# A change to a kernel

A Trainium2 kernel in raw Bass. Each change is traced through the code before it is run; then its result is given, and at the end why.

## The inputs

The reference program's inputs, by name, type and shape:

~~~text
L0_attn_a_x: float32 [8, 512, 256]
L0_attn_a_Wq: float32 [512, 256]
L0_attn_a_Wkv_down: float32 [64, 256]
L0_attn_a_Wk_up: float32 [512, 64]
L0_attn_a_Wv_up: float32 [512, 64]
L0_attn_a_Wo: float32 [256, 512]
L0_attn_b_w_qkv: float32 [256, 768]
L0_attn_b_b_qkv: float32 [768]
L0_attn_b_w_out: float32 [256, 256]
L0_attn_b_b_out: float32 [256]
L0_ffn_wqkv: float32 [2, 256, 1536]
L0_ffn_q_scale: float32 [2, 64]
L0_ffn_k_scale: float32 [2, 64]
L0_ffn_wo: float32 [2, 512, 256]
L0_ffn_ln_g: float32 [2, 256]
L0_ffn_ln_b: float32 [2, 256]
L0_ffn_w1: float32 [2, 256, 1364]
L0_ffn_b1: float32 [2, 1364]
L0_ffn_w2: float32 [2, 682, 256]
L0_ffn_b2: float32 [2, 256]
~~~

## The kernel

This version passes the check below. Parts that the changes do not touch are left out, as marked.

~~~python
from contextlib import ExitStack
import numpy as np
import concourse.bass as bass
from concourse import mybir
F32 = mybir.dt.float32
ALU = mybir.AluOpType
ACT = mybir.ActivationFunctionType
AX = mybir.AxisListType.X
P = 128
SEQS, TOKENS, DIM = 8, 512, 256
TILES = TOKENS // P
FC = DIM // P
HEADS, HD = 8, 64
INNER = HEADS * HD
PAIRS = HEADS // 2
RANK = 64
BHEADS, BHD, BROW = 16, 16, 32
GROUPS = BHEADS * BROW // P
HID = int(DIM * 4 * 2 / 3)
HC = -(-HID // P)
# ... lines 21 to 24 left out
DEN_MIN, DEN_MAX = 1e-12, 2.0 ** 62
MASKED = -1e30
LOW = 3e38
EXP_TABLES = "natural_log_exp_and_others"
PLAN = [("a", 0), ("f", 0), ("f", 1), ("b", 0), ("f", 0), ("f", 1)]
UNITS = len(PLAN) * SEQS
BSTEPS = GROUPS * 4 * 2
def stage_of(u):
    return PLAN[u // SEQS][0]
def depth_of(u):
    return PLAN[u // SEQS][1]
STEPS = {"a": 2 * HEADS, "f": HEADS, "b": BSTEPS}
# ... lines 37 to 39 left out
    slots, before, last = {}, {}, {}
    n_prob = 0
    for n, (u, k) in enumerate(ATT):
        ring = 4 if stage_of(u) == "b" else 3
# ... lines 44 to 46 left out
        before[u, k] = {kind: last.get(name) for kind, name in names.items()}
# ... lines 48 to 50 left out
SLOTS, BEFORE = ring_slots()
# ... lines 52 to 66 stand in the diff
        return 2.8 if i % 2 else 0.0
    if kind in B_COST and st == "b":
        return B_COST[kind][0] + B_COST[kind][1] * (i % 4 + 1)
    if kind in ("bden", "bdot"):
# ... lines 71 to 75 left out
    if kind in by_stage:
        return by_stage[kind][st]
# ... lines 78 to 91 stand in the diff
    return max([v for v in range(u) if stage_of(v) != "f" or depth_of(v) == 0], default=-1)
def parts_of(u):
    st, n, b = stage_of(u), u // SEQS, u % SEQS
    steps, out = STEPS[st], []
    final = (lambda k, i=0: (k, u, i))
    def put(kind, i, due, *follows):
        out.append((kind, i, due, [f for f in follows if f is not None]))
# ... lines 99 to 104 left out
    def used(v):
        return ("mix", v, STEPS[stage_of(v)] - 1) if v >= 0 else None
    h = u - 1.0
    if b == 0:
        old = u - 1
        put("load_in", 0, h, *([] if n == 0 else [("qk", old, 3), ("vv", old, 1)] if PLAN[n - 1][0] == "f" else
                               [("aq", old, 1), ("ak", old, 1), ("av", old, 1)] if PLAN[n - 1][0] == "a" else [("row", old, 3)]))
        if st == "f":
            v = old if PLAN[n - 1][0] != "b" else old - SEQS
            put("load_rot", 0, h, ("ak", v, 1), ("av", v, 1), ("sin", v, 3), ("cos", v, 3), ("nrm_h", old, 0))
# ... lines 115 to 126 stand in the diff
        if st == "f":
# ... lines 128 to 134 stand in the diff
    put("xt_c", 0, h + .02, final("xt"), ("qk", u - 1, 3), ("vv", u - 1, 1), ("aq", u - 1, 1), ("lat", u - 1, 0),
# ... lines 136 to 177 left out
    for k in range(steps):
# ... lines 179 to 185 stand in the diff
            if k % 8 == 0:
# ... lines 187 to 201 left out
        else:
# ... lines 203 to 206 left out
            put("low", k, at, final("score", k | 1), *scaled, *(turned if st == "f" else []))
# ... lines 208 to 213 stand in the diff
        put("pt_a", k, at + 2 / steps, final("turn_a", k), *mixed)
# ... lines 215 to 229 stand in the diff
    put("bn_f", 0, u + 1, final("res"), ("nrm_f", max(v for v in range(-1, u) if v < 0 or stage_of(v) == "f"), 0))
# ... lines 231 to 236 left out
    put("xt2_c", 0, u + 1.2, final("xt2"), ("up_h", u - 1, 2), ("load_up", n * SEQS, 0))
# ... lines 238 to 244 stand in the diff
        put("hid", i, u + 1.6 + .1 * i, final("up_h", i), final("gelu"))
# ... lines 246 to 252 left out
            put("store", 0, u + 2, final("back"))
# ... lines 254 to 261 stand in the diff
    parts, queues = {}, {}
    for u in range(UNITS):
        for kind, i, due, follows in parts_of(u):
            parts[kind, u, i] = (due, follows)
            queues.setdefault(kind, []).append((kind, u, i))
    heads = {kind: 0 for kind in queues}
# ... lines 268 to 274 stand in the diff
            at = 0.0
            for f in parts[part][1]:
                if f in parts:
                    if f not in end:
                        return None
# ... lines 280 to 286 stand in the diff
                            return None
                        at = max(at, end[f] - cost(kind, u, i))
            ready[part] = at
# ... lines 290 to 304 stand in the diff
                at = max(end[r] for r in last) + HOP
            if best is None or at < best[0]:
                best = (at, f"{ring}{k}")
        return best
    left = len(parts)
    while left:
        pick = None
        for e in free_at:
            able = []
            for kind in queues:
# ... lines 315 to 318 left out
                if at is None:
# ... lines 320 to 326 stand in the diff
                able.append((max(at, free_at[e]), parts[part][0], part, where))
# ... lines 328 to 332 left out
        start, due, part, where = pick
        kind, u, i = part
# ... lines 335 to 339 left out
        free_at[e] = stop
# ... lines 341 to 347 stand in the diff
    return order, place, before, queues
ORDER, PLACE, HELD, QUEUES = ordered()
NTH = {part: k + 1 for kind in QUEUES for k, part in enumerate(QUEUES[kind])}
def nth(kind, u, i=0):
    return NTH.get((kind, u, i), 0)
# ... lines 353 to 356 left out
        self.eng, self.seen = eng, {}
    def wait_ge(self, sem, value):
        if value > self.seen.get(id(sem), 0):
            self.seen[id(sem)] = value
            self.eng.wait_ge(sem, value)
class Signals:
# ... lines 363 to 369 stand in the diff
    stack = ExitStack()
    with stack:
        def sb(name, *shape):
            return stack.enter_context(nc.sbuf_tensor(name, [P, *shape], F32))
        S = {name: stack.enter_context(nc.semaphore("s_" + name)) for name in SEMS}
        S_X = [stack.enter_context(nc.semaphore(f"s_x{b}")) for b in range(SEQS)]
        S_SAVED = [stack.enter_context(nc.semaphore(f"s_saved{b}")) for b in range(SEQS)]
        resid = sb("resid", SEQS, TILES, DIM)
# ... lines 378 to 381 left out
        w_down = sb("w_down", HC, DIM)
        rot = sb("rot", 4, TILES, HD)
        qk_scale = sb("qk_scale", 2, HD)
# ... lines 385 to 395 stand in the diff
        v = [sb(f"v{s}", TILES, TOKENS) for s in range(2)]
        o_t = sb("o_t", PAIRS, TOKENS)
# ... lines 398 to 400 left out
        shifted = sb("shifted", TILES, P)
        hid = sb("hid", HC, TOKENS)
        raw = [sb(f"raw{s}", 2 * INNER) for s in range(2)]
# ... lines 404 to 407 left out
        ss = [sb(f"ss{s}", 2, 16) for s in range(2)]
# ... lines 409 to 411 left out
        st = {f"st{i}": sb(f"st{i}", 16) for i in range(4)}
        prob = {f"prob{i}": sb(f"prob{i}", 2 * TOKENS) for i in range(3)}
        prob_t = {f"pt{i}": sb(f"pt{i}", 2 * TOKENS) for i in range(2)}
# ... lines 415 to 418 left out
        b_inv = [x_t2[:, :, :].rearrange("p c n -> p (c n)"), x_n2[:, :, :].rearrange("p t f -> p (t f)"),
# ... lines 420 to 433 stand in the diff
        def resid_ready(gate, u):
# ... lines 435 to 449 left out
        def psum_read(pe, part):
# ... lines 451 to 478 left out
            elif kind == "up_h":
                pe.wait_ge(S["hid"], nth("hid", u, i))
            elif kind == "proj":
# ... lines 482 to 491 stand in the diff
                pe.wait_ge(S["low"], low_count(u, i))
# ... lines 493 to 496 left out
        def prob_free(gate, u, i):
            if BEFORE[u, i]["prob"]:
                gate.wait_ge(S["turn_a"], nth("turn_a", *BEFORE[u, i]["prob"]))
                gate.wait_ge(S["turn_b"], nth("turn_b", *BEFORE[u, i]["prob"]))
# ... lines 501 to 507 stand in the diff
            if BEFORE[u, i]["pt"]:
                gate.wait_ge(S["mix"], nth("mix", *paired(*BEFORE[u, i]["pt"])))
        def att_done(gate, u):
            if u >= 0:
                gate.wait_ge(S["mix"], nth("mix", u, STEPS[stage_of(u)] - 1))
# ... lines 513 to 540 left out
        def tensor_program(eng):
            pe = Gate(eng)
            def mm(out, lhsT, rhs, start, stop):
# ... lines 544 to 554 stand in the diff
                    if stage_of(u) == "f" and depth_of(u):
# ... lines 556 to 628 left out
# ... lines 629 to 636 stand in the diff
                elif kind == "score" and stage_of(u) == "f":
                    pe.wait_ge(S["q_c"], nth("q_c", u, TILES - 1))
# ... lines 639 to 659 left out
                elif kind in ("bden", "bdot"):
# ... lines 661 to 663 left out
                    for k in range(2):
                        r = 32 * (2 * (i // 4 % 2) + k)
                        rows = slice(r, r + BHD + (2 if kind == "bden" else 0))
# ... lines 667 to 672 stand in the diff
                        pe.wait_ge(S["wt_b"], nth("inv", u, i))
# ... lines 674 to 681 left out
                    elif stage_of(u) == "a":
                        for kb in (0, 1) if first else (2, 3):
# ... lines 684 to 698 stand in the diff
                    pt = prob_t[SLOTS[u, i]["pt"]]
                    if stage_of(u) == "f":
                        pe.wait_ge(S["v_c"], nth("v_c", u, 1))
                        for kb in range(TILES):
                            w = P * min(2, TILES - kb)
                            for j in (0, 1):
                                h = i - 1 + j
                                pt = prob_t[SLOTS[u, h]["pt"]]
                                last = mm(o_ps[64 * j:64 * j + 64, P * kb:P * kb + w], v[s][:, kb, h * HD:(h + 1) * HD],
# ... lines 708 to 714 stand in the diff
                            for j in (0, 1):
                                h = 2 * (i // 4) + j
                                pt = prob_t[SLOTS[u, i - 1 + j]["pt"]]
                                last = mm(o_ps[64 * j:64 * j + 64, 256 * half:256 * half + 256],
                                          v[s][:, kb, h * HD:(h + 1) * HD], pt[:, kb * 256:kb * 256 + 256],
# ... lines 720 to 737 stand in the diff
                                  w_out[:, c * DIM:(c + 1) * DIM], c == 0, c == PAIRS - 1)
                    last.then_inc(S["proj"], 1)
# ... lines 740 to 765 left out
        def scalar_program(eng):
            act = Gate(eng)
            table = [None]
            def exp_tables():
                if table[0] != "exp":
                    table[0] = "exp"
                    eng.preload_act_table_set(EXP_TABLES)
            for part in ORDER["ACT"]:
# ... lines 774 to 820 left out
                elif kind == "bsq":
# ... lines 822 to 828 left out
                    eng.activation(v[s][:, i, :].rearrange("p (h e) -> p h e", e=BROW)[:, :, 0:BHD],
                                   row[:, 2 * DIM:3 * DIM].rearrange("p (h e) -> p h e", e=BHD), ACT.Copy
                                   ).then_inc(S["bv"], 1)
# ... lines 832 to 842 stand in the diff
                    act.wait_ge(S["bdot"], o)
# ... lines 844 to 879 left out
                elif kind == "exp":
                    pr, sm = prob[SLOTS[u, i]["prob"]], st[SLOTS[u, i]["st"]]
                    w = P * (i % 4 + 1)
# ... lines 883 to 904 stand in the diff
                    eng.activation(hid[:, 0:HC - 1, :], hid[:, 0:HC - 1, :], ACT.Gelu)
                    eng.activation(hid[0:HLAST, HC - 1, :], hid[0:HLAST, HC - 1, :], ACT.Gelu).then_inc(S["gelu"], 1)
        @block.vector
        def vector_program(eng):
# ... lines 909 to 915 left out
            for part in ORDER["DVE"]:
# ... lines 917 to 956 left out
                    eng.tensor_reduce(small, heads(sq[:, :]), AX, ALU.add).then_inc(S["ss"], 1)
# ... lines 958 to 963 left out
                    eng.tensor_tensor(out[:, :], out[:, :], sines[(o - 1) % 2][:, :], ALU.add).then_inc(S["add"], 1)
# ... lines 965 to 990 left out
                elif kind == "bss":
# ... lines 992 to 998 left out
                    last.then_inc(S["bss"], 1)
# ... lines 1000 to 1006 stand in the diff
# ... lines 1007 to 1013 left out
                elif kind == "bmul":
# ... lines 1015 to 1028 left out
                    dve.wait_ge(S["bmax"], o)
                    eng.tensor_scalar(sm[:, 0:2], sm[:, 8:10], -1.0, None, ALU.mult).then_inc(S["bmul"], 1)
# ... lines 1031 to 1037 stand in the diff
                    for t in range(TILES):
# ... lines 1039 to 1041 left out
                elif kind == "low" and stage_of(u) == "a":
# ... lines 1043 to 1045 left out
                    eng.tensor_reduce(sm[:, 0:2], wide[PLACE["score", u, i]][:, :].rearrange("p (t n) -> p t n", t=2), AX,
# ... lines 1047 to 1053 stand in the diff
                        pr = prob[SLOTS[u, i]["prob"]]
                        eng.reciprocal(sm[:, 4:6], sm[:, 2:4]).then_inc(S["inv"], 1)
# ... lines 1056 to 1077 stand in the diff
                    if stage_of(u) == "b":
                        dve.wait_ge(S["bias_b"], nth("bias_b", u))
                    eng.tensor_tensor(dst, wide[PLACE["proj", u, 0]][:, :], dst, ALU.add).then_inc(S["res"], 1)
                elif kind == "bn_f":
                    dve.wait_ge(S["res"], nth("res", u))
# ... lines 1083 to 1089 stand in the diff
                    last.then_inc(S["bn_f"], 1)
                    dve.wait_ge(S["bn_f"], 2 * o - 1)
# ... lines 1092 to 1143 left out
                    eng.tensor_tensor(dst, wide[PLACE["down", u, 0]][:, :], dst, ALU.add).then_inc(S["res2"], 1)
        @block.gpsimd
        def gpsimd_program(eng):
# ... lines 1147 to 1152 left out
            for part in ORDER["POOL"]:
# ... lines 1154 to 1156 left out
                if kind == "rstd_h":
                    pool.wait_ge(S["var_h"], o)
                    eng.tensor_tensor(stat_h[:, 96:96 + TILES], stat_h[:, 80:80 + TILES], minus_half[:, 0:TILES], ALU.pow
# ... lines 1160 to 1167 stand in the diff
                    ones = lambda a, at: a.rearrange("p g (c e) -> p (g c) e", e=BROW)[:, :, at:at + 1]
# ... lines 1169 to 1181 left out
                elif kind == "pad_out":
                    pool.wait_ge(S["proj"], nth("proj", u - 1, TILES - 1))
# ... lines 1184 to 1190 stand in the diff
                    pool.wait_ge(S["rot"], f_count(n))
                    pool.wait_ge(S["add"], o - 2)
# ... lines 1193 to 1220 left out
                    eng.tensor_tensor(den, den, inv, ALU.mult).then_inc(S["bclose"], 1)
                elif kind == "wt":
                    pr, sm = prob[SLOTS[u, i]["prob"]], st[SLOTS[u, i]["st"]]
                    pool.wait_ge(S["inv"], o)
                    if stage_of(u) == "f":
# ... lines 1226 to 1238 stand in the diff
                    eng.tensor_tensor(stat_f[:, 96:96 + TILES], stat_f[:, 80:80 + TILES], minus_half[:, 0:TILES], ALU.pow
# ... lines 1240 to 1252 left out
        def sync_program(eng):
            sp = Gate(eng)
            def dma(dst, src):
                return eng.dma_start(dst, src, allow_slow_non_contiguous=True)
# ... lines 1257 to 1260 left out
            dma(resid[:, 0], d["x"][0].rearrange("(t p) f -> p t f", p=P)).then_inc(S_X[0], 16)
# ... lines 1262 to 1269 stand in the diff
                what, depth = PLAN[n]
# ... lines 1271 to 1290 left out
                elif kind == "load_out":
# ... lines 1292 to 1295 left out
                    elif what == "b":
                        sp.wait_ge(S["pad_out"], nth("pad_out", u))
                        for j in range(4):
# ... lines 1299 to 1304 stand in the diff
                    if PLAN[n - 1][0] == "a":
# ... lines 1306 to 1314 left out
                elif kind == "load_up":
                    if depth:
                        sp.wait_ge(S["down"], nth("down", u - 1, TILES - 1))
                        sp.wait_ge(S["hid"], nth("hid", u - 1, HC // 2 - 1))
                        sp.wait_ge(S["bias"], nth("bias", u - 1))
# ... lines 1320 to 1326 stand in the diff
                    for side in range(2):
# ... lines 1328 to 1339 left out
                elif kind == "moved":
# ... lines 1341 to 1347 stand in the diff
                    sp.wait_ge(S["back"], o_before(part))
# ... lines 1349 to 1356 left out
def constants():
# ... lines 1358 to 1364 left out
    scale = base[None, :].astype(np.float64) ** power[:, None].astype(np.float64)
    scale = np.concatenate([scale, scale], axis=-1)
    cos, sin = np.cos(freqs.astype(np.float64)), np.sin(freqs.astype(np.float64))
# ... lines 1368 to 1371 left out
    own = np.where(j > i, MASKED, 0.0)
    previous = np.where(j < i, MASKED, 0.0)
# ... lines 1374 to 1380 stand in the diff
    from concourse.bass_utils import run_bass_kernel_spmd
# ... lines 1382 to 1396 left out
    d["kept"] = nc.dram_tensor("kept", (SEQS, P, TILES * DIM), F32).ap()
# ... lines 1398 to 1400 left out
~~~

## The check

Each version is built for the chip and then run in the instruction-level simulator with its race detector on. The run must end, and the outputs must be finite and agree with the reference within bounds. A version can fail by a data race, a semaphore race, a deadlock, NaN or inf, wrong values, a read of memory that it has not written, or a refusal by the build. The simulator fills memory that was never written with NaN and refuses most reads of bytes that still belong to an earlier tile. The race detector takes semaphore waits and drains, with what follows from them, as order. Queue order serves between TensorE's matmuls and transposes, except in the row-tile case below; on another engine it does not order a compute instruction's write after an earlier compute instruction's read, whatever the distance. It also counts as data races, when nothing orders them, two engines on one PSUM bank and 32-partition quadrant, reads included; two matmuls from different row tiles of one tiling mode into one bank and quadrant; and two Pool instructions in which different Q7 cores both read or both write the same 16 partitions, the cores being counted from each operand's start partition. A wait on an engine's compute instruction covers its earlier compute instructions. Most reads of SBUF or PSUM bytes last written under another tensor's name are refused, padding included.

## Change 1, to the kernel above

~~~diff
--- before.py
+++ after.py
@@ -52,15 +52,15 @@
 ENGINE = {}
 for _e, _kinds in {
         "PE": "xt qk vv spread aq lat ak av bqkv bk bq score bden bdot turn_a turn_b mix proj xt2 up_g up_h down",
-        "ACT": "xt_c raw v_c q_c aq_c lat_c av_c bsq bk_c bq_c bnum bguess exp pt_a out gelu",
-        "DVE": "bn_h nrm_h cos ss join k_c ak_c row bss bclip bmul low inv pt_b res bn_f bn_f2 nrm_f xt2_c gate hid res2",
+        "ACT": "xt_c raw v_c q_c aq_c lat_c av_c bsq bk_c bq_c bnum bguess exp pt_a out olog gelu",
+        "DVE": "bn_h nrm_h cos ss join k_c ak_c row bss bclip bmul low inv pt_b keep_a keep_b out_b res bn_f bn_f2 nrm_f xt2_c gate hid res2",
         "POOL": "rstd_h sin rn brow bias_b bclose wt rstd_f bias back rot pad_out pad_down pad_v",
         "SP": "load_in load_out load_rot load_up kept moved back_in store"}.items():
     for _k in _kinds.split():
         ENGINE[_k] = _e
-B_COST = {"bclip": (0.15, 0.27), "bnum": (0.1, 0.27), "bguess": (0.25, 0.54), "bclose": (0.2, 0.6), "bmul": (0.4, 0.55),
-          "exp": (0.7, 0.3), "inv": (0.8, 0.0), "wt": (0.3, 0.6), "turn_a": (0.05, 0.14), "turn_b": (0.05, 0.14),
-          "pt_a": (0.12, 0.135), "pt_b": (0.12, 0.135), "mix": (0.1, 0.25)}
+B_COST = {"bclip": (0.15, 0.27), "bnum": (0.1, 0.27), "bguess": (0.25, 0.54), "bclose": (0.2, 0.6), "bmul": (0.6, 0.55),
+          "exp": (0.25, 0.26), "turn_a": (0.05, 0.14), "turn_b": (0.05, 0.14), "keep_a": (0.1, 0.135),
+          "keep_b": (0.1, 0.135), "mix": (0.1, 0.5)}
 def cost(kind, u, i):
     st = stage_of(u)
     if kind in ("score", "mix") and st != "b":
@@ -78,14 +78,14 @@
     flat = {"xt": 1.2, "qk": 3.6, "vv": 3.6, "spread": 1.2, "aq": 3.6, "lat": 1.8, "ak": 1.8, "av": 1.8, "bqkv": 2.7,
             "bk": 0.6, "bq": 0.6, "proj": 1.9, "xt2": 1.2, "up_g": 3.6, "up_h": 3.6, "down": 2.8,
             "xt_c": 1.3, "raw": 2.2, "v_c": 1.1, "q_c": 0.7, "aq_c": 1.1, "lat_c": 0.6, "av_c": 1.1, "bsq": 1.3,
-            "bk_c": 0.65, "bq_c": 0.65, "out": 0.7,
+            "bk_c": 0.65, "bq_c": 0.65, "out": 0.7, "olog": 1.3, "out_b": 2.1,
             "gelu": 5.6, "bn_h": 2.4, "nrm_h": 1.3, "cos": 1.4, "ss": 1.5, "join": 2.7, "k_c": 0.65, "ak_c": 1.25,
             "row": 1.1, "bss": 0.9, "res": 1.3,
             "bn_f": 1.0, "bn_f2": 1.8, "nrm_f": 1.9, "xt2_c": 1.4, "gate": 1.5, "hid": 1.6, "res2": 1.3,
             "rstd_h": 1.2, "sin": 3.4, "rn": 3.4, "brow": 3.0, "bias_b": 2.5,
             "rstd_f": 1.2, "bias": 2.5, "back": 2.5, "rot": 4.0, "pad_out": 1.0, "pad_down": 0.3, "pad_v": 4.0}
     return flat.get(kind, 0.2)
-LANDING = {"load_in": 9.0, "load_out": 6.0, "load_rot": 6.0, "load_up": 12.0, "kept": 5.0, "moved": 2.6, "back_in": 4.0}
+LANDING = {"load_in": 9.0, "load_out": 6.0, "load_rot": 6.0, "load_up": 12.0, "kept": 5.0, "moved": 3.2, "back_in": 4.0}
 def paired(u, k):
     return (u, k if stage_of(u) == "b" else k | 1)
 def normed_before(u):
@@ -115,12 +115,12 @@
             put("rot", 0, h, final("load_rot"))
         if st == "b":
             put("pad_out", 0, u, ("proj", old, 3))
-        put("load_out", 0, u, ("proj", old, 3), final("pad_out"))
+        put("load_out", 0, u, ("proj", old, 3), final("pad_out"), ("bias", old, 0) if st == "b" else None)
         if st == "f":
             if depth_of(u) == 0:
-                put("pad_down", 0, u, used(old) if u > SEQS else None)
+                put("pad_down", 0, u, ("out_b", old, PAIRS - 1))
             put("load_up", 0, u, ("down", old, 3), ("hid", old, 2), ("bias", old, 0), final("pad_down"),
-                used(old) if depth_of(u) == 0 and u > SEQS else None)
+                ("out_b", old, PAIRS - 1))
     if st != "f" or depth_of(u) == 0:
         put("bn_h", 0, h, made(), ("nrm_h", normed_before(u), 0))
         put("rstd_h", 0, h, final("bn_h"))
@@ -128,7 +128,7 @@
             put("kept", 0, h, made())
         put("nrm_h", 0, h, final("rstd_h"), final("kept"), ("xt", u - 1, 0), ("spread", u - 1, 3))
         if st == "b":
-            put("bias_b", 0, u, final("nrm_h"))
+            put("bias_b", 0, u, final("nrm_h"), ("load_out", n * SEQS, 0))
             if b < 2:
                 put("pad_v", 0, h, used(u - 2), used(u - 1) if u % SEQS == 0 else None)
     put("xt", 0, h + .02, final("nrm_h"), made())
@@ -179,7 +179,7 @@
         old = BEFORE[u, k]
         at = u + k / steps
         turned = [("turn_a", *old["prob"]), ("turn_b", *old["prob"])] if old["prob"] else []
-        scaled = [("wt", *old["st"]), ("inv", *old["st"])] if old["st"] else []
+        scaled = [("wt", *old["st"]), ("inv", *old["st"]), ("exp", *old["st"])] if old["st"] else []
         mixed = [("mix", *paired(*old["pt"]))] if old["pt"] else []
         if st == "b":
             g = k // 8
@@ -208,6 +208,16 @@
             late = 0.0
         at += late
         put("exp", k, at + 1 / steps, final("bmul" if st == "b" else "low", k), *turned)
+        if st == "b":
+            clear = [("out", u - 1, PAIRS - 1)] if b == 0 else []
+            for side in "ab":
+                put("turn_" + side, k, at + 2 / steps, final("exp", k), *clear)
+                put("keep_" + side, k, at + 2 / steps, final("turn_" + side, k), *mixed)
+            put("mix", k, at + 3 / steps, final("keep_a", k), final("keep_b", k), final("bsq", 3), ("proj", u - 1, 3))
+            if k % 8 == 7:
+                put("olog", k // 8, at + 3 / steps, final("mix", k), ("down", u - 1, 3), ("nrm_f", u - 1, 0))
+                put("out_b", k // 8, at + 3 / steps, final("olog", k // 8), ("proj", u - 1, 3))
+            continue
         put("inv", k, at + 1 / steps, final("exp", k))
         put("wt", k, at + 1 / steps, final("inv", k))
         put("turn_a", k, at + 2 / steps, final("wt", k), final("inv", k))
@@ -215,15 +225,17 @@
         put("turn_b", k, at + 2 / steps, final("wt", k), final("inv", k))
         put("pt_b", k, at + 2 / steps, final("turn_b", k), *mixed)
         per = PER_OUT[st]
-        v_ready = {"a": final("av_c", 1), "f": final("v_c", 1), "b": final("bsq", 3)}[st]
+        v_ready = {"a": final("av_c", 1), "f": final("v_c", 1)}[st]
         first = k // per - 1
         o_free = ("out", u, first) if first >= 0 else (("out", u - 1, PAIRS - 1) if u else None)
-        pair_first = [final("pt_a", k - 1), final("pt_b", k - 1)] if st != "b" and k % 2 else []
+        pair_first = [final("pt_a", k - 1), final("pt_b", k - 1)] if k % 2 else []
+        pair_first += [("keep_a", u - 1, BSTEPS - 1), ("keep_b", u - 1, BSTEPS - 1)]
         put("mix", k, at + 3 / steps, final("pt_a", k), final("pt_b", k), v_ready, o_free, *pair_first)
         if k % per == per - 1:
             put("out", k // per, at + 3 / steps, final("mix", k), ("proj", u - 1, 3))
     for i in range(TILES):
-        put("proj", i, u + 1, final("out", PAIRS - 1), ("load_out", n * SEQS, 0))
+        put("proj", i, u + 1, final("out_b" if st == "b" else "out", PAIRS - 1),
+            ("load_out", n * SEQS, 0))
     put("res", 0, u + 1, final("proj", 3), final("bias_b"))
     if st != "f":
         return out
@@ -238,7 +250,7 @@
     for i in range(HC // 2):
         put("up_g", i, u + 1.2 + .12 * i, final("xt2_c"))
         put("gate", i, u + 1.2 + .12 * i, final("up_g", i), ("down", u - 1, 3), ("bden", u - 1, BSTEPS - 1), ("bdot", u - 1, BSTEPS - 1),
-            ("bmul", u - 1, BSTEPS - 1))
+            ("bmul", u - 1, BSTEPS - 1), ("out_b", u - 1, PAIRS - 1))
     put("gelu", 0, u + 1.5, final("gate", HC // 2 - 1))
     for i in range(HC // 2):
         put("up_h", i, u + 1.6 + .1 * i, final("xt2_c"), final("gate", HC // 2 - 1))
@@ -254,8 +266,10 @@
     return out
 READERS = {"xt": ["xt_c"], "qk": ["raw"], "vv": ["v_c"], "spread": ["q_c", "k_c"], "aq": ["aq_c"], "lat": ["lat_c"],
            "ak": ["ak_c"], "av": ["av_c"], "bqkv": ["row"], "bk": ["bk_c"], "bq": ["bq_c"], "bden": ["bclip"],
-           "bdot": ["bnum"], "score": ["low", "exp"], "turn_a": ["pt_a"], "turn_b": ["pt_b"], "xt2": ["xt2_c"],
+           "bdot": ["bnum"], "score": ["low", "exp"], "turn_a": ["pt_a", "keep_a"], "turn_b": ["pt_b", "keep_b"], "mix": ["out_b"], "xt2": ["xt2_c"],
            "up_g": ["gate"], "up_h": ["hid"], "proj": ["res"], "down": ["res2"]}
+def first_of(kind, u, i):
+    return 0 if kind in ("proj", "down") else i - i % 8 if kind == "mix" else i
 NARROW = ("bk", "bq", "turn_a", "turn_b")
 HOP = 0.2
 def ordered():
@@ -268,7 +282,7 @@
     free_at = {e: 0.0 for e in ("PE", "ACT", "DVE", "POOL", "SP")}
     order = {e: [] for e in free_at}
     end, place, before = {}, {}, {}
-    rings = {"wide": [None] * 3, "narrow": [None]}
+    rings = {"wide": [None] * 3, "narrow": [None] * 2}
     ready = {}
     def ready_at(part):
         if part not in ready:
@@ -280,7 +294,7 @@
                     same = ENGINE[f[0]] == ENGINE[part[0]]
                     at = max(at, end[f] + (0.06 if same else HOP))
             kind, u, i = part
-            for r in READERS.get(kind, ()):
+            for r in READERS.get(kind, ()) if kind != "mix" else ():
                 for f in parts.get((r, u, i), (0, ()))[1]:
                     if f in parts and f[0] != kind and f[0] not in READERS[kind]:
                         if f not in end:
@@ -290,15 +304,17 @@
         return ready[part]
     def buffer_at(part):
         kind, u, i = part
-        if kind in ("proj", "down") and i:
-            return 0.0, place[kind, u, 0]
+        if first_of(kind, u, i) != i:
+            return 0.0, place[kind, u, first_of(kind, u, i)]
         ring = "narrow" if kind in NARROW else "wide"
         best = None
         for k, holder in enumerate(rings[ring]):
+            if ring == "narrow" and k and stage_of(u) != "b":
+                continue
             at = 0.0
             if holder is not None:
                 hk, hu, hi = holder
-                last = [(r, hu, 0 if hk in ("proj", "down") else hi) for r in READERS[hk]]
+                last = [(r, hu, hi // 8 if hk == "mix" else 0 if hk in ("proj", "down") else hi) for r in READERS[hk]]
                 last = [r for r in last if r in parts]
                 if any(r not in end for r in last):
                     continue
@@ -320,7 +336,8 @@
                     continue
                 where = None
                 if e == "PE":
-                    got = buffer_at(part) if kind in READERS else (0.0, None)
+                    held = kind in READERS and (kind != "mix" or stage_of(part[1]) == "b")
+                    got = buffer_at(part) if held else (0.0, None)
                     if got is None:
                         continue
                     at, where = max(at, got[0]), got[1]
@@ -341,7 +358,7 @@
         end[part] = stop + LANDING.get(kind, 0.0)
         if where is not None:
             ring, k = where.rstrip("0123456789"), int(where[-1])
-            if not (kind in ("proj", "down") and i):
+            if first_of(kind, u, i) == i:
                 before[part] = rings[ring][k]
                 rings[ring][k] = part
             place[part] = where
@@ -363,7 +380,7 @@
     pass
 SEMS = ("const zero bn_h var_h rstd_h nrm_h xt xt_c qk raw sq sin cos ss clip rn add join spread q_c k_c vv v_c "
         "aq aq_c lat lat_c ak ak_c av av_c bqkv row bsq bv bss brow bk bk_c bq bq_c bias_b "
-        "score bden bdot low inv exp wt wt_b bclip bnum bln bguess bclose binv bmax bmul bsum turn_a turn_b pt_a pt_b mix out "
+        "score bden bdot low inv exp wt wt_b bclip bnum bln bguess bclose binv bmax bmul turn_a turn_b pt_a pt_b keep_a keep_b mix out olog oexp osum out_b "
         "proj res moved bn_f bn_f2 var_f rstd_f nrm_f bias xt2 xt2_c up_g gate gelu up_h hid down res2 back_in back store "
         "load_in load_out load_small load_up load_down load_rot rot pad_v pad_out pad_down").split()
 def build(nc, d):
@@ -385,11 +402,10 @@
         ln_gb = sb("ln_gb", 2, FC)
         bias_up = sb("bias_up", 2 * HC)
         bias_row = sb("bias_row", DIM)
-        bias_b = sb("bias_b", DIM)
         ident = sb("ident", P)
         local_mask = sb("local_mask", 2 * P)
         causal_floor = sb("causal_floor", P)
-        causal_ones = sb("causal_ones", P)
+        causal_keep = sb("causal_keep", TOKENS)
         minus_half = sb("minus_half", 16)
         q_t = [sb(f"q_t{s}", PAIRS, TOKENS) for s in range(2)]
         k_t = [sb(f"k_t{s}", PAIRS, TOKENS) for s in range(2)]
@@ -420,14 +436,17 @@
                  b_hid[:, 2048:3072]]
         q_rows = [b_hid[:, 512 * i:512 * i + 512] for i in range(2)]
         k_rows = [b_hid[:, 1024 + 512 * i:1536 + 512 * i] for i in range(2)]
+        b_weight = shifted[:, :, :].rearrange("p t n -> p (t n)")
+        b_sum = w_down[:, :, :].rearrange("p c n -> p (c n)")[:, 1024:1536]
         qkv_bias = w_in[:, 2304:2304 + 3 * DIM]
         wide = {f"wide{i}": stack.enter_context(nc.psum_tensor(f"wide{i}", [P, 1024], F32)) for i in range(3)}
         o_ps = stack.enter_context(nc.psum_tensor("o_ps", [P, 512], F32))
         turn_ps = stack.enter_context(nc.psum_tensor("turn_ps", [P, 512], F32))
+        narrow = {"narrow0": turn_ps, "narrow1": o_ps}
         def rows4(a, t, lo, n):
             return a[:, :, t * P:(t + 1) * P].rearrange("p g (h e) -> p g h e", e=BROW)[:, :, :, lo:lo + n]
         def load_count(n, of):
-            per = {"load_in": {"a": 4, "f": 1, "b": 2}, "load_out": {"a": 1, "f": 1, "b": 4}}[of]
+            per = {"load_in": {"a": 4, "f": 1, "b": 2}, "load_out": {"a": 1, "f": 1, "b": 5}}[of]
             return 16 * sum(per[PLAN[k][0]] for k in range(n + 1))
         def f_count(n):
             return sum(PLAN[k][0] == "f" for k in range(n + 1))
@@ -482,10 +501,15 @@
                 pe.wait_ge(S["res"], nth("res", u))
             elif kind == "down":
                 pe.wait_ge(S["res2"], nth("res2", u))
+            elif kind in ("turn_a", "turn_b") and stage_of(u) == "b":
+                side = kind[-1]
+                pe.wait_ge(S["keep_" + side], nth("keep_" + side, u, i))
             elif kind == "turn_a":
                 pe.wait_ge(S["pt_a"], nth("pt_a", u, i))
             elif kind == "turn_b":
                 pe.wait_ge(S["pt_b"], nth("pt_b", u, i))
+            elif kind == "mix":
+                pe.wait_ge(S["out_b"], nth("out_b", u, i // 8))
             elif kind == "score" and stage_of(u) == "a":
                 pe.wait_ge(S["exp"], nth("exp", u, i))
             elif kind == "score":
@@ -501,7 +525,10 @@
         def st_free(gate, u, i):
             if BEFORE[u, i]["st"]:
                 v, j = BEFORE[u, i]["st"]
-                gate.wait_ge(S["wt"], nth("wt", v, j))
+                if stage_of(v) == "b":
+                    gate.wait_ge(S["exp"], nth("exp", v, j))
+                else:
+                    gate.wait_ge(S["wt"], nth("wt", v, j))
                 if stage_of(v) == "a":
                     gate.wait_ge(S["wt_b"], nth("inv", v, j))
         def pt_free(gate, u, i):
@@ -544,11 +571,11 @@
                 return eng.matmul(out, lhsT, rhs, start=start, stop=stop, skip_group_check=True)
             def tr(out, in_):
                 return eng.transpose(out, in_, ident[:, :])
-            pe.wait_ge(S["const"], 16 * 5)
+            pe.wait_ge(S["const"], 16 * 4)
             for part in ORDER["PE"]:
                 kind, u, i = part
                 s, n, b = u % 2, u // SEQS, u % SEQS
-                ps = wide.get(PLACE.get(part))
+                ps = wide.get(PLACE.get(part), narrow.get(PLACE.get(part)))
                 if HELD.get(part):
                     psum_read(pe, HELD[part])
                 if kind == "xt":
@@ -629,8 +656,10 @@
                 elif kind in ("bk", "bq"):
                     pe.wait_ge(S["brow"], nth("brow", u, TILES - 1))
                     src = (k_t if kind == "bk" else q_t)[s]
+                    if u == 3 * SEQS:
+                        pe.wait_ge(S["out"], nth("out", u - 1, PAIRS - 1))
                     for t in range(TILES):
-                        last = tr(turn_ps[:, t * P:(t + 1) * P], src[:, i, t * P:(t + 1) * P])
+                        last = tr(ps[:, t * P:(t + 1) * P], src[:, i, t * P:(t + 1) * P])
                     last.then_inc(S[kind], 1)
                 elif kind == "score" and i % 2 == 0:
                     continue
@@ -667,6 +696,14 @@
                         last = mm(ps[:, 512 * k:512 * k + P * (t + 1)], q_rows[g % 2][rows, t * P:(t + 1) * P],
                                   k_rows[g % 2][rows, 0:P * (t + 1)], True, True)
                     last.then_inc(S[kind], 1)
+                elif kind in ("turn_a", "turn_b") and stage_of(u) == "b":
+                    pe.wait_ge(S["exp"], nth("exp", u, i))
+                    if u == 3 * SEQS:
+                        pe.wait_ge(S["out"], nth("out", u - 1, PAIRS - 1))
+                    at = 0 if kind == "turn_a" else P * (i % 4 + 1)
+                    for kb in range(i % 4 + 1):
+                        last = tr(ps[:, kb * P:(kb + 1) * P], prob[SLOTS[u, i]["prob"]][:, at + kb * P:at + (kb + 1) * P])
+                    last.then_inc(S[kind], 1)
                 elif kind in ("turn_a", "turn_b"):
                     pe.wait_ge(S["wt"], nth("wt", u, i))
                     if stage_of(u) == "a":
@@ -684,15 +721,27 @@
                             for k in range(2):
                                 at = (kb % 2) * 256 + k * P
                                 last = tr(turn_ps[:, at:at + P], src[:, k * 512 + kb * P:k * 512 + (kb + 1) * P])
-                    else:
-                        w = P * (i % 4 + 1)
-                        for kb in range(i % 4 + 1):
-                            col = kb * P + (0 if first else w)
-                            last = tr(turn_ps[:, kb * P:(kb + 1) * P], src[:, col:col + P])
                     last.then_inc(S[kind], 1)
                 elif kind == "mix" and stage_of(u) != "b" and i % 2 == 0:
                     continue
+                elif kind == "mix" and stage_of(u) == "b":
+                    pe.wait_ge(S["keep_a"], nth("keep_a", u, i))
+                    pe.wait_ge(S["keep_b"], nth("keep_b", u, i))
+                    pe.wait_ge(S["bv"], nth("bsq", u, TILES - 1))
+                    pt, t = prob_t[SLOTS[u, i]["pt"]], i % 4
+                    for kb in range(t + 1):
+                        for what in range(2):
+                            for k in range(2):
+                                h = 2 * (i // 4) + k
+                                r = BROW * (h % 4)
+                                last = mm(ps[r:r + BROW, 512 * what + t * P:512 * what + (t + 1) * P],
+                                          causal_keep[:, 0:BROW] if what else v[s][:, kb, h * BROW:(h + 1) * BROW],
+                                          pt[:, 512 * k + kb * P:512 * k + (kb + 1) * P], kb == t == 0, kb == t)
+                    last.then_inc(S["mix"], 1)
                 elif kind == "mix":
+                    if u == 4 * SEQS:
+                        pe.wait_ge(S["keep_a"], nth("keep_a", u - 1, BSTEPS - 1))
+                        pe.wait_ge(S["keep_b"], nth("keep_b", u - 1, BSTEPS - 1))
                     pe.wait_ge(S["pt_a"], nth("pt_a", u, i))
                     pe.wait_ge(S["pt_b"], nth("pt_b", u, i))
                     pe.wait_ge(S["out"], nth("out", u, i // PER_OUT[stage_of(u)]) - 1)
@@ -708,7 +757,7 @@
                                           pt[:, 256 * kb:256 * kb + w], kb == 0, kb == TILES - 1)
                                 if kb == TILES - 1 and j == 0:
                                     last.then_inc(S["mix"], 1)
-                    elif stage_of(u) == "a":
+                    else:
                         pe.wait_ge(S["av_c"], nth("av_c", u, 1))
                         half = i // 2 % 2
                         for kb in range(TILES):
@@ -720,18 +769,12 @@
                                           kb == 0 and half == 0, kb == TILES - 1)
                                 if kb == TILES - 1 and j == 0:
                                     last.then_inc(S["mix"], 1)
-                    else:
-                        pe.wait_ge(S["bv"], nth("bsq", u, TILES - 1))
-                        t = i % 4
-                        for kb in range(t + 1):
-                            for k in range(2):
-                                h = 2 * (i // 4) + k
-                                r = BROW * (h % 4)
-                                last = mm(o_ps[r:r + BROW, t * P:(t + 1) * P], v[s][:, kb, h * BROW:(h + 1) * BROW],
-                                          pt[:, 512 * k + kb * P:512 * k + (kb + 1) * P], kb == t == 0, kb == t)
                     last.then_inc(S["mix"], 1)
                 elif kind == "proj":
-                    pe.wait_ge(S["out"], nth("out", u, PAIRS - 1))
+                    if stage_of(u) == "b":
+                        pe.wait_ge(S["out_b"], nth("out_b", u, PAIRS - 1))
+                    else:
+                        pe.wait_ge(S["out"], nth("out", u, PAIRS - 1))
                     pe.wait_ge(S["load_out"], load_count(n, "load_out"))
                     for c in range(PAIRS):
                         last = mm(ps[:, i * DIM:(i + 1) * DIM], o_t[:, c, i * P:(i + 1) * P],
@@ -832,11 +875,11 @@
                 elif kind == "bk_c":
                     act.wait_ge(S["bk"], o)
                     rows_free(act, u, i)
-                    eng.activation(k_rows[i % 2], turn_ps[:, :], ACT.Copy).then_inc(S["bk_c"], 1)
+                    eng.activation(k_rows[i % 2], narrow[PLACE["bk", u, i]][:, :], ACT.Copy).then_inc(S["bk_c"], 1)
                 elif kind == "bq_c":
                     act.wait_ge(S["bq"], o)
                     rows_free(act, u, i)
-                    eng.activation(q_rows[i % 2], turn_ps[:, :], ACT.Copy).then_inc(S["bq_c"], 1)
+                    eng.activation(q_rows[i % 2], narrow[PLACE["bq", u, i]][:, :], ACT.Copy).then_inc(S["bq_c"], 1)
                 elif kind == "bnum":
                     w = P * (i % 4 + 1)
                     exp_tables()
@@ -883,22 +926,28 @@
                     exp_tables()
                     act.wait_ge(S["bmul"], nth("bmul", u, i))
                     for k in range(2):
-                        early, own = slice(k * w, k * w + w - P), slice(k * w + w - P, k * w + w)
-                        if w > P:
-                            eng.activation(pr[:, early], pr[:, early], ACT.Exp, bias=sm[:, k:k + 1],
-                                           accum_out=sm[:, 2 + k:3 + k])
-                        last = eng.activation(pr[:, own], pr[:, own], ACT.Exp, bias=sm[:, k:k + 1])
+                        side = slice(k * w, k * w + w)
+                        last = eng.activation(pr[:, side], pr[:, side], ACT.Exp, bias=sm[:, k:k + 1])
                     last.then_inc(S["exp"], 1)
                 elif kind == "pt_a":
                     act.wait_ge(S["turn_a"], o)
                     pt_free(act, u, i)
                     pt = prob_t[SLOTS[u, i]["pt"]]
-                    w = P * (i % 4 + 1) if stage_of(u) == "b" else 512
-                    eng.activation(pt[:, 0:w], turn_ps[:, 0:w], ACT.Copy).then_inc(S["pt_a"], 1)
+                    eng.activation(pt[:, 0:512], turn_ps[:, :], ACT.Copy).then_inc(S["pt_a"], 1)
                 elif kind == "out":
                     act.wait_ge(S["mix"], nth("mix", u, PER_OUT[stage_of(u)] * (i + 1) - 1))
                     act.wait_ge(S["proj"], nth("proj", u - 1, TILES - 1))
                     eng.activation(o_t[:, i, :], o_ps[:, :], ACT.Copy).then_inc(S["out"], 1)
+                elif kind == "olog":
+                    ps = wide[PLACE["mix", u, 8 * i]]
+                    exp_tables()
+                    act.wait_ge(S["mix"], nth("mix", u, 8 * i + 7))
+                    act.wait_ge(S["out_b"], o - 1)
+                    if u == 3 * SEQS:
+                        act.wait_ge(S["nrm_f"], nth("nrm_f", u - 1))
+                    eng.activation(b_weight, ps[:, 512:1024], ACT.Ln).then_inc(S["olog"], 1)
+                    act.wait_ge(S["olog"], o)
+                    eng.activation(b_weight, b_weight, ACT.Exp, scale=-1.0).then_inc(S["oexp"], 1)
                 elif kind == "gelu":
                     table[0] = "gelu"
                     act.wait_ge(S["gate"], nth("gate", u, HC // 2 - 1))
@@ -1000,7 +1049,7 @@
                 elif kind == "bclip":
                     w = P * (i % 4 + 1)
                     den, ps = b_den[(o - 1) % 3][:, 0:2 * w], wide[PLACE["bden", u, i]]
-                    dve.wait_ge(S["const"], 16 * 5)
+                    dve.wait_ge(S["const"], 16 * 4)
                     dve.wait_ge(S["bden"], o)
                     dve.wait_ge(S["bmul"], o - 3)
                     if u == 3 * SEQS:
@@ -1031,7 +1080,7 @@
                 elif kind == "low" and stage_of(u) == "f":
                     pr, sm = prob[SLOTS[u, i]["prob"]], st[SLOTS[u, i]["st"]]
                     ps = wide[PLACE["score", u, i]]
-                    dve.wait_ge(S["const"], 16 * 5)
+                    dve.wait_ge(S["const"], 16 * 4)
                     dve.wait_ge(S["score"], nth("score", u, i))
                     prob_free(dve, u, i)
                     st_free(dve, u, i)
@@ -1047,7 +1096,7 @@
                                       ALU.max, negate=True).then_inc(S["low"], 1)
                 elif kind == "inv":
                     sm = st[SLOTS[u, i]["st"]]
-                    dve.wait_ge(S["exp"], o)
+                    dve.wait_ge(S["exp"], nth("exp", u, i))
                     if stage_of(u) == "f":
                         eng.reciprocal(sm[:, 8:12], sm[:, 4:8]).then_inc(S["inv"], 1)
                     elif stage_of(u) == "a":
@@ -1056,22 +1105,31 @@
                         dve.wait_ge(S["inv"], o)
                         eng.tensor_scalar(pr[:, 512:1024], pr[:, 512:1024], sm[:, 5:6], 1.0, ALU.mult, ALU.mult
                                           ).then_inc(S["wt_b"], 1)
-                    else:
-                        pr, w = prob[SLOTS[u, i]["prob"]], P * (i % 4 + 1)
-                        for k in range(2):
-                            own = slice(k * w + w - P, k * w + w)
-                            last = eng.tensor_tensor_reduce(pr[:, own], pr[:, own], causal_ones[:, :], 1.0,
-                                                            sm[:, 2 + k:3 + k] if w > P else 0.0, ALU.mult, ALU.add,
-                                                            sm[:, 4 + k:5 + k])
-                        last.then_inc(S["bsum"], 1)
-                        dve.wait_ge(S["bsum"], nth("inv", u, i) - nth("inv", 3 * SEQS - 1, HEADS - 1))
-                        eng.reciprocal(sm[:, 6:8], sm[:, 4:6]).then_inc(S["inv"], 1)
                 elif kind == "pt_b":
                     dve.wait_ge(S["turn_b"], nth("turn_b", u, i))
                     pt_free(dve, u, i)
                     pt = prob_t[SLOTS[u, i]["pt"]]
-                    w = {"f": 384, "a": 512, "b": P * (i % 4 + 1)}[stage_of(u)]
+                    w = 384 if stage_of(u) == "f" else 512
                     eng.tensor_copy(pt[:, 512:512 + w], turn_ps[:, 0:w]).then_inc(S["pt_b"], 1)
+                elif kind in ("keep_a", "keep_b"):
+                    turn, at, w = "turn_" + kind[-1], 0 if kind == "keep_a" else 512, P * (i % 4 + 1)
+                    dve.wait_ge(S[turn], nth(turn, u, i))
+                    pt_free(dve, u, i)
+                    eng.tensor_tensor(prob_t[SLOTS[u, i]["pt"]][:, at:at + w], narrow[PLACE[turn, u, i]][:, 0:w],
+                                      causal_keep[:, 512 - w:512], ALU.mult).then_inc(S[kind], 1)
+                elif kind == "out_b":
+                    ps = wide[PLACE["mix", u, 8 * i]]
+                    dve.wait_ge(S["oexp"], o)
+                    dve.wait_ge(S["proj"], nth("proj", u - 1, TILES - 1))
+                    if u == 3 * SEQS:
+                        dve.wait_ge(S["down"], nth("down", u - 1, TILES - 1))
+                    eng.tensor_tensor(b_sum, ps[:, 512:1024], b_weight, ALU.mult).then_inc(S["osum"], 1)
+                    dve.wait_ge(S["osum"], 2 * o - 1)
+                    eng.scalar_tensor_tensor(out=b_weight, in0=b_sum, scalar=2.0, in1=b_weight, op0=ALU.subtract,
+                                             op1=ALU.mult).then_inc(S["osum"], 1)
+                    dve.wait_ge(S["osum"], 2 * o)
+                    eng.scalar_tensor_tensor(out=o_t[:, i, :], in0=ps[:, 0:512], scalar=-1.0, in1=b_weight, op0=ALU.mult,
+                                             op1=ALU.mult).then_inc(S["out_b"], 1)
                 elif kind == "res":
                     dst = resid[:, b].rearrange("p t f -> p (t f)")
                     dve.wait_ge(S["proj"], nth("proj", u, TILES - 1))
@@ -1083,7 +1141,7 @@
                     for t in range(TILES):
                         last = eng.bn_stats(stat_f[:, 12 * t:12 * t + 6], resid[:, b, t, 0:P])
                 elif kind == "bn_f2":
-                    dve.wait_ge(S["moved"], 32 * o)
+                    dve.wait_ge(S["moved"], 48 * o)
                     dve.wait_ge(S["zero"], 3)
                     for t in range(TILES):
                         last = eng.bn_stats(stat_f[:, 12 * t + 6:12 * t + 12], shifted[:, t, :])
@@ -1160,8 +1218,8 @@
                                       ).then_inc(S["rstd_h"], 1)
                 elif kind == "bias_b":
                     pool.wait_ge(S["nrm_h"], nth("nrm_h", u))
-                    pool.wait_ge(S["const"], 16 * 5)
-                    eng.tensor_tensor(resid[:, b], resid[:, b], bias_b[:, :].unsqueeze(1).to_broadcast([P, TILES, DIM]),
+                    pool.wait_ge(S["load_out"], load_count(n, "load_out"))
+                    eng.tensor_tensor(resid[:, b], resid[:, b], bias_row[:, :].unsqueeze(1).to_broadcast([P, TILES, DIM]),
                                       ALU.add).then_inc(S["bias_b"], 1)
                 elif kind == "pad_v":
                     att_done(pool, u - 2)
@@ -1184,7 +1242,7 @@
                     eng.memset(w_out[:, :], 0.0).then_inc(S["pad_out"], 1)
                 elif kind == "pad_down":
                     if u > SEQS:
-                        att_done(pool, u - 1)
+                        pool.wait_ge(S["out_b"], nth("out_b", u - 1, PAIRS - 1))
                     eng.memset(w_down[:, HC - 1, :], 0.0).then_inc(S["pad_down"], 1)
                 elif kind == "sin":
                     pool.wait_ge(S["raw"], o)
@@ -1226,13 +1284,8 @@
                         for t in range(TILES):
                             last = eng.tensor_scalar(pr[:, local_span(t)], pr[:, local_span(t)], sm[:, 8 + t:9 + t], 1.0,
                                                      ALU.mult, ALU.mult)
-                    elif stage_of(u) == "a":
+                    else:
                         last = eng.tensor_scalar(pr[:, 0:512], pr[:, 0:512], sm[:, 4:5], 1.0, ALU.mult, ALU.mult)
-                    else:
-                        w = P * (i % 4 + 1)
-                        for k in range(2):
-                            side = slice(k * w, k * w + w)
-                            last = eng.tensor_scalar(pr[:, side], pr[:, side], sm[:, 6 + k:7 + k], 1.0, ALU.mult, ALU.mult)
                     last.then_inc(S["wt"], 1)
                 elif kind == "rstd_f":
                     pool.wait_ge(S["var_f"], o)
@@ -1262,8 +1315,7 @@
             dma(ident[:, :], d["ident"]).then_inc(S["const"], 16)
             dma(local_mask[:, :], d["local_mask"]).then_inc(S["const"], 16)
             dma(causal_floor[:, :], d["causal_floor"]).then_inc(S["const"], 16)
-            dma(causal_ones[:, :], d["causal_ones"]).then_inc(S["const"], 16)
-            dma(bias_b[:, :], d["b_bout"].unsqueeze(0).to_broadcast([P, DIM])).then_inc(S["const"], 16)
+            dma(causal_keep[:, :], d["causal_keep"]).then_inc(S["const"], 16)
             for part in ORDER["SP"]:
                 kind, u, i = part
                 n, b = u // SEQS, u % SEQS
@@ -1299,6 +1351,8 @@
                             dma(over(w_out[32 * j:32 * j + BHD, :], GROUPS),
                                 d["b_wout"].rearrange("(g j e) n -> j e g n", g=GROUPS, e=BHD)[j]
                                 ).then_inc(S["load_out"], 16)
+                        sp.wait_ge(S["bias"], nth("bias", u - 1))
+                        dma(bias_row[:, :], d["b_bout"].unsqueeze(0).to_broadcast([P, DIM])).then_inc(S["load_out"], 16)
                     else:
                         dma(over(w_out[:, :], PAIRS), rows_of(d["f_wo"][depth])).then_inc(S["load_out"], 16)
                 elif kind == "load_rot":
@@ -1320,7 +1374,8 @@
                     else:
                         sp.wait_ge(S["pad_down"], nth("pad_down", u))
                         if u > SEQS:
-                            att_done(sp, u - 1)
+                            sp.wait_ge(S["out_b"], nth("out_b", u - 1, PAIRS - 1))
+                            sp.wait_ge(S["bias_b"], nth("bias_b", u - 1))
                     dma(w_up[:, :, :], rows_of(d["f_w1"][depth])).then_inc(S["load_up"], 16)
                     dma(ln_gb[:, 0, :], d["f_lg"][depth].rearrange("(c p) -> p c", p=P)).then_inc(S["load_small"], 16)
                     dma(ln_gb[:, 1, :], d["f_lb"][depth].rearrange("(c p) -> p c", p=P)).then_inc(S["load_small"], 16)
@@ -1341,7 +1396,8 @@
                     sp.wait_ge(S["res"], nth("res", u))
                     sp.wait_ge(S["nrm_f"], nth("nrm_f", u - 1))
                     sp.wait_ge(S["zero"], 3)
-                    dma(shifted[1:P, :, :], resid[0:P - 1, b, :, P:DIM]).then_inc(S["moved"], 16)
+                    dma(shifted[1:113, :, :], resid[0:112, b, :, P:DIM]).then_inc(S["moved"], 16)
+                    dma(shifted[113:P, :, :], resid[112:P - 1, b, :, P:DIM]).then_inc(S["moved"], 16)
                     dma(shifted[0:1, 1:TILES, :], resid[P - 1:P, b, 0:TILES - 1, P:DIM]).then_inc(S["moved"], 16)
                 elif kind == "back_in":
                     sp.wait_ge(S["xt2"], nth("xt2", u))
@@ -1374,7 +1430,7 @@
     return {
         "ident": np.eye(P), "rotary": rotary,
         "local_mask": np.concatenate([previous, own], axis=1),
-        "causal_floor": np.where(j > i, DEN_MAX, DEN_MIN), "causal_ones": np.where(j > i, 0.0, 1.0),
+        "causal_floor": np.where(j > i, DEN_MAX, DEN_MIN), "causal_keep": np.concatenate([np.ones((P, 3 * P)), np.where(i > j, 0.0, 1.0)], axis=1),
     }
 def kernel(**inputs):
     import concourse.bacc as bacc
~~~

### Trace

1. Hunks in order.
- ENGINE, B_COST, cost and LANDING: new kinds `olog` (ACT), `keep_a`, `keep_b` and `out_b` (DVE). For stage "b", `inv`, `wt`, `pt_a`, `pt_b` and `out` go.
- Part lists: new follows for `load_out`, `pad_down`, `load_up`, `bias_b`, the stage b attention chain, `proj` and `gate`.
- READERS, `first_of` and rings: stage b `mix` takes a `wide` buffer for eight steps; the narrow ring gets a second member, `o_ps`, for stage b.
- SEMS: `bsum` goes; `keep_a keep_b olog oexp osum out_b` come.
- Buffers: `bias_b` is dropped for `bias_row`; `causal_ones` becomes `causal_keep` of 512 columns; `b_weight` aliases all of `shifted`; `b_sum` aliases `w_down` columns 1024:1536.
- PE: `bk`, `bq`, turns and `mix` for stage b. ACT: whole-row exp, and `olog`. DVE: `keep_*`, `out_b`.
- POOL: `bias_b` and `pad_down` waits. SP: four constants, a fifth `load_out` transfer, a three-part `moved`. `constants` follows.

2. Constant count. The printed constant loads lose `causal_ones` and `bias_b` and gain `causal_keep`, a net loss of one, so 5 becomes 4. Every changed wait says `16 * 4`. `load_out` for "b" makes 4+1 DMAs, and the table says 5. `moved` makes three DMAs and `bn_f2` waits `48 * o`. These counts agree.

3. Mask. `causal_keep` is 384 columns of ones followed by `np.where(i > j, 0.0, 1.0)`. At t=0, w=128 and the slice 384:512 is the diagonal block alone. At t=3, w=512 gives three blocks of ones and then the diagonal. After the transpose the partition is the key and the column the query, so key > query is zeroed. `causal_keep[:, 0:BROW]` is all ones, which makes the second product the sum over keys, repeated on 32 rows.

4. Stage b `mix` flags. For i=8g, t=0, kb=0: `start` is true for each of the two quadrants, in both banks (`what` 0 and 1). At i=8g+4 the other two quadrants start. For t=1, kb=0, start is false. The columns t*P onward have clear bits, so kb=0 overwrites and kb=1 adds; the Trainium skill's PSUM page states this per-column behaviour with clearing per bank and quadrant. At i=8g+7, t=3, it works likewise. Contraction uses 128 rows, so no different row tiles meet. Values are sound.

5. Narrow ring and `o_ps`. Does a stage b transpose write `o_ps` while the previous f unit's `out` still reads it? `if u == 3 * SEQS: pe.wait_ge(S["out"], nth("out", u - 1, PAIRS - 1))` stands before both turn and `bk`/`bq`. Could that wait precede the f `mix` in PE order and hang? For turns, `clear` orders it. For `bk` the follows are left out; `ready_at` also applies the follows of `bk_c`, which writes `k_rows` in `b_hid`. What those follows hold is not printed. On the way back, `mix` at u=32 waits for `keep_a` and `keep_b` of unit 31. That side closes.

6. The wide ring with a held `mix`. `buffer_at` returns the place of step 8g for later steps, and the holder is released by `out_b` through `r, hu, hi // 8`. `psum_read` waits `nth("out_b", u, i // 8)`. With three buffers, one is left held while `bden`/`bdot` rotate through two. The greedy scheduler only places a part whose buffer's readers are done; no cycle shows in the printed lines.

7. `out_b` arithmetic. `b_weight` = exp(-ln s) = w. `b_sum` = s*w; next `(b_sum - 2) * w`; then `ps * -1 * that` = o*w*(2 - s*w). Each step waits on `osum` at 2o-1 and 2o. Each has at most one PSUM tensor input, as the PSUM page demands. The next `olog` waits `out_b >= o - 1`, so `b_weight` is not overwritten early.

8. `b_sum` in `w_down`. The first write waits `down` of unit 23. The reload for u=32 waits `out_b` of unit 31, and `pad_down` does too. Chunks 4 and 5 are reloaded and padded, so `w_down` recovers.

9. `bias_row`. The load for b waits `bias` of u-1=23; `bias_b` waits the full `load_out` count; the overwrite by `load_up` at u=32 waits `bias_b` of 31. Closed.

10. `b_weight` in `shifted`: ordering. At u=24 `olog` waits `nrm_f` of unit 23, the last f reader. At u=32 `moved` waits `res` of 32, which is later on DVE than `out_b` of 31. No race there.

11. `b_weight` in `shifted`: contents. Does `shifted` recover as `w_down` does? `moved` writes `shifted[1:113, :, :]`, `shifted[113:P, :, :]` and `shifted[0:1, 1:TILES, :]`. Partition 0, tile 0, 128 columns, is written by none of them. It is the row before token 0, which a token shift needs as zero. Both `moved` and `bn_f2` wait `S["zero"], 3`, a constant, so the zeroing is done once at the start, in lines not printed and not altered.

12. What lies there at u=32? `b_weight` is `shifted[:, :, :]` flattened to 512 columns, so columns 0:128 on partition 0 are exactly that row. `olog` writes `[P, 512]` over it, then `out_b` leaves `(s*w - 2)*w`, about -1/s, for 4 groups in each of units 24 to 31. No printed or changed line zeroes it again: `pad_down`, `pad_out` and `pad_v` touch other buffers, and the diff adds no memset.

13. Follow it on. `bn_f2` at u=32 runs `bn_stats` over `shifted[:, t, :]`, t=0 included, so token 0 of each sequence gets statistics with -1/s instead of zeros in half its 256 channels. The same stale row serves all units 32 to 47, both closing f depths. The values are finite and of order up to one, and token 0 is a key for later positions. The tensor name is the same, so no read is refused. The earlier f units 8 to 23 are right.

14. Weighing. Step 11 holds on every schedule and needs only the printed writes of `moved` against the full-width writes of `olog` and `out_b`. The unprinted follows of step 5 are merely possible. No NaN arises, since s is positive. The forecast is finite output that disagrees with the reference, through the lost zero row of `shifted`.

Verdict before the run: it gives wrong values (chance of passing: 8 in 100).

### Result

The version failed with a data race.

~~~text
PsumBankConflict: PSUM bank conflict (core 0): Activation READ(turn_ps) and the earlier PE WRITE(turn_ps) both use PSUM bank 7, partitions 0-31, and nothing orders them: the earlier instruction is PE instruction #11764 and engine Activation is only synchronized with PE instructions through #11760.
Prior Instruction I-15105 :  PE Matmult out=[dt.float32@turn_ps_set+384:[[512, 128], [1, 128]]] in=[dt.float32@ident_set:[[128, 128], [1, 128]], dt.float32@prob2_set+512:[[1024, 128], [1, 128]]] start_tensor_calc=True stop_tensor_calc=True is_transpose=True tile_size=(128, 128) tile_position=(0, 0)  update:S[s_turn_a]++1
Current Instruction I-26578 : ACT Activation out=[dt.float32@pt0_set:[[1024, 128], [1, 512]]] in=[dt.float32@turn_ps_set:[[512, 128], [1, 512]], 0, 1, 0] func=ActivationFunctionType.Copy  update:S[s_pt_a]++1
~~~

## Trying a fix

The Activation copy into `pt0` reads `turn_ps` while PE transpose #11764, which increments `turn_a`, is unordered with it; Activation is synchronized only through #11760. Change 1 drops stage b `pt_a` but keeps stage b `turn_a`, so `o` in `act.wait_ge(S["turn_a"], o)` no longer names the same step. Before unit 24 both kinds count 256; units 24 to 31 add 256 turns alone. At unit 32, step 0, `o` is 257 but 513 is needed. The wait must use `nth("turn_a", u, i)`, as `pt_b` does; `inv` was already converted.

Steps 11 to 13 show a separate fault behind it: `shifted` loses its zero row. Clearing that row once before unit 32's `bn_f2`, ordered by `out_b` and `osum`, keeps the `b_weight` alias.

~~~diff
--- before.py
+++ after.py
@@ -931,5 +931,5 @@
                     last.then_inc(S["exp"], 1)
                 elif kind == "pt_a":
-                    act.wait_ge(S["turn_a"], o)
+                    act.wait_ge(S["turn_a"], nth("turn_a", u, i))
                     pt_free(act, u, i)
                     pt = prob_t[SLOTS[u, i]["pt"]]
@@ -1142,4 +1142,8 @@
                         last = eng.bn_stats(stat_f[:, 12 * t:12 * t + 6], resid[:, b, t, 0:P])
                 elif kind == "bn_f2":
+                    if u == 4 * SEQS:
+                        dve.wait_ge(S["out_b"], nth("out_b", u - 1, PAIRS - 1))
+                        eng.memset(shifted[0:1, 0, :], 0.0).then_inc(S["osum"], 1)
+                        dve.wait_ge(S["osum"], 2 * nth("out_b", u - 1, PAIRS - 1) + 1)
                     dve.wait_ge(S["moved"], 48 * o)
                     dve.wait_ge(S["zero"], 3)
~~~

The exact turn count puts each `pt_a` after its own transposes. The memset follows the last `out_b`, touches bytes that no `moved` transfer writes, and is awaited before `bn_stats`. Its extra `osum` increment comes after every other one, so no earlier count shifts. The remaining risk is another count in a left-out line that still assumes stage b `inv`, `wt`, `pt_a` or `out`, or a further fault after unit 32. Passing is more likely than not. Chance of passing: 77 in 100.

The patched version passed the check.

The run confirms that the exact `turn_a` count closes the race; it was not run on a chip. That line cures the fault and adds no order beyond what is needed. The `memset` with its two DVE waits was never tested alone. "`shifted` loses its zero row" is a guess that no left-out line restores that row; the pass does not prove it. The patch keeps the whole change.

## Why change 1 failed

A wait that uses the consumer's ordinal as the producer's count holds only while the two kinds stay one to one. Before the change each `turn_a` had a `pt_a`, stage b included, which protected the copy. On a chip the copy may take stale data, and the Trainium skill's PSUM page says that this overlap in one bank and quadrant raises `PSUM_COLLISION` and that colliding readers mostly get wrong data (not run).

The trace in hindsight. No step visited the `pt_a` wait. Step 1 summarised ACT as "whole-row exp, and `olog`", though the same hunk rewrites `pt_a` and keeps `act.wait_ge(S["turn_a"], o)` in view. The diff itself replaces `o` by `nth("exp", u, i)` in `inv` for the same reason, and `pt_b` already used `nth`; both pointed to this line.

Steps 11 to 14 forecast wrong values from the zero row of `shifted`. Steps 11 and 12 inferred from the printed lines that the row is zeroed once, at the start, and that nothing restores it; left-out lines decide that. Step 14 then said that step 11 "needs only the printed writes of `moved` against the full-width writes of `olog` and `out_b`", which is false for that reason, and its forecast is not the failure that the run reported. No run shows wrong values from this row: the failing version stopped at the race, and the patched version clears the row.

To carry over. When a change alters how many instructions of a consumer or of its producer a stage has, and not the other alike, recount every wait that uses the consumer's own ordinal as the producer's semaphore value, from that stage on.
